# A change to a kernel

A Trainium2 kernel in raw Bass. Each change is traced through the code before it is run; then its result is given, and at the end why.

## The inputs

From the reference program:

~~~python
kernel_name = 'mk_gnn_resnorm_d2_gnn_r8_b22fe6'
~~~

The reference program's inputs, by name, type and shape:

~~~text
x: float32 [6250, 128]
src: int32 [200000]
dst: int32 [200000]
edge_attr_128: float32 [200000, 128]
L0_gnn_global_feats: float32 [256, 64]
L0_gnn_W: float32 [128, 320]
L1_gnn_W1: float32 [128, 128]
L1_gnn_b1: float32 [128]
L1_gnn_g1: float32 [128]
L1_gnn_bt1: float32 [128]
L1_gnn_We1: float32 [256, 128]
L1_gnn_be1: float32 [128]
L1_gnn_We2: float32 [128, 1]
L1_gnn_be2: float32 [1]
L1_gnn_Wn1: float32 [128, 128]
L1_gnn_bn1: float32 [128]
L1_gnn_Wn2: float32 [128, 1]
L1_gnn_bn2: float32 [1]
L1_gnn_Wg: float32 [256, 128]
L1_gnn_bg: float32 [128]
L1_gnn_g2: float32 [128]
L1_gnn_bt2: float32 [128]
~~~

## The kernel

This version passes the check below. Parts that the changes do not touch are left out, as marked.

~~~python
from contextlib import ExitStack
import concourse.bass as bass
from concourse import mybir
F32 = mybir.dt.float32
BF16 = mybir.dt.bfloat16
I32 = mybir.dt.int32
ALU = mybir.AluOpType
ACT = mybir.ActivationFunctionType
AX = mybir.AxisListType
DVE = mybir.EngineType.DVE
SP = mybir.EngineType.SP
P = 128
J = 4
CHUNK = P * J
W0 = 64
W = 40
PARTS = 3
# ... lines 18 to 22 left out
def gnn_pair(nc, n_nodes, n_edges, io):
    n_chunks = -(-n_edges // CHUNK)
    last_start = n_edges - CHUNK
    repeated = (n_chunks * CHUNK - n_edges) // J
    n_blocks = -(-n_nodes // P)
# ... lines 28 to 32 left out
    n_pairs = -(-n_chunks // 2)
    GB = 4
    n_groups = -(-n_blocks // GB)
    blocks_of = [min(GB, n_blocks - GB * g) for g in range(n_groups)]
# ... lines 37 to 42 left out
    with ctx:
        def sb(name, shape, dt=F32):
            return ctx.enter_context(nc.sbuf_tensor(name, shape, dt))
# ... lines 46 to 49 left out
        sums = sb("sums", [P, 2, columns])
        aggr = sums[:, 0, :]
        x_rows = sb("x_rows", [P, n_blocks, P])
        gathered = x_rows[:, :, :].rearrange("p b f -> p (b f)")[:, 0:G_SLOTS * J * 2 * P] \
            .rearrange("p (s j f) -> p s j f", s=G_SLOTS, j=J)
        x1_rows = sb("x1_rows", [P, n_blocks, P])
        h_cols = sb("h_cols", [P, padded])
        ring = sb("ring", [P, 21 * BANK])
        edge_ring = ring[:, 0:V_SLOTS * SUPER * J * P].rearrange("p (s c j f) -> p s c j f", s=V_SLOTS, c=SUPER, j=J)
        x1_flat = x1_rows[:, :, :].rearrange("p b f -> p (b f)")
        early = [0]
        def early_temp(cols):
            early[0] += cols
            assert early[0] <= n_blocks * P
            return x1_flat[:, early[0] - cols:early[0]]
# ... lines 65 to 77 left out
        widest = sb("widest", [1, 2])
        widest_i = sb("widest_i", [1, 1], I32)
        ident = sb("ident", [P, P])
        ident_b = sb("ident_b", [P, P], BF16)
        ones = sb("ones", [P, P])
        ones_b = sb("ones_b", [P, P], BF16)
        iota_i = sb("iota_i", [P, WP], I32)
        iota1_i = sb("iota1_i", [P, W0], I32)
        iota1 = sb("iota1", [P, W0])
        eps = sb("eps", [P, 1])
        w_node = sb("w_node", [P, P])
# ... lines 89 to 95 stand in the diff
        wg_h = sb("wg_h", [P, P])
        wg_a = sb("wg_a", [P, P])
# ... lines 98 to 107 stand in the diff
        pair_rows = sb("pair_rows", [P, 2, P])
        onehot3 = sb("onehot3", [P, 3, J, WP], BF16)
        onehot3_t = sb("onehot3_t", [WP, 2, J, P], BF16)
# ... lines 111 to 119 left out
        stats = sb("stats", [P, 2, GB, 6])
        moments = sb("moments", [P, 2, GB, 2])
        rstd = sb("rstd", [P, 2, GB])
# ... lines 123 to 128 stand in the diff
            at[0] += cols * depth
            a = a if dt == F32 else a.bitcast(dt)
            return a.rearrange("p (s c) -> p s c", s=depth)
        GC = GB * P
        pre = temp(GC)
        soft = temp(GC)
        y1 = temp(GC)
# ... lines 136 to 141 stand in the diff
        const_bank = bank[7]
        iota3_p = const_bank[:, 0:WP]
        iota1_p = const_bank[:, 128:128 + W]
        count_out = const_bank[:, 256:256 + n_blocks]
        names = {}
        def done(name):
            if name not in names:
                names[name] = sem("s_" + name)
            return names[name]
        def need(eng, name, n):
            if n >= 0:
                eng.wait_ge(done(name), n + 1)
        def loaded(eng, name, n=1):
            eng.wait_ge(done(name), 16 * n)
        def slot_uses(k, slots):
            return (n_groups - k + slots - 1) // slots
        def whole_blocks(g):
            return blocks_of[g] - (1 if g == n_groups - 1 and tail_nodes else 0)
        def out_dmas(k, end):
            return sum((whole_blocks(g) > 0) + (whole_blocks(g) < blocks_of[g]) for g in range(k, end, 2))
        def block_cols(g):
            return slice(g * GC, g * GC + blocks_of[g] * P)
# ... lines 164 to 182 left out
        XW_EVERY = 8
        def edge_sums(eng, out, values, hot):
            for j in range(J):
                last = eng.matmul(out, hot[:, j, :], values[:, j, :], start=(j == 0), stop=(j == J - 1), skip_group_check=True)
            return last
        def edge_counts(eng, out, hot):
            half = hot.bitcast(BF16).rearrange("p j (w t) -> p j w t", t=2)
            for j in range(J):
                last = eng.matmul(out, ones_b[:, :], half[:, j, :, 1], start=(j == 0), stop=(j == J - 1), skip_group_check=True)
# ... lines 192 to 198 left out
        def turn_onehot3(eng, out, hot):
            for j in range(J):
                last = eng.transpose(out[:, j, :], hot[:, j, :], ident_b[:, :])
            return last
        def dst_part(eng, out, hot_t, win):
            for j in range(J):
                last = eng.matmul(out[:, j, :], hot_t[:, j, :], win, start=True, stop=True, skip_group_check=True)
# ... lines 206 to 208 left out
        def edge_dots(eng, out, hid):
            for j in range(J):
                last = eng.scalar_tensor_tensor(hid[:, j, :], hid[:, j, :], 0.0, wide["we2"][:, :], ALU.max,
                                                ALU.mult, accum_out=out[:, j:j + 1])
            return last
        def weigh(eng, out, dst, wt):
            for j in range(J):
                last = eng.tensor_scalar(out[:, j, :], iota1_p, dst[:, j:j + 1], wt[:, j:j + 1], ALU.is_equal, ALU.mult)
            return last
        def weighted_sums(eng, out, rows_, hot):
            for j in range(J):
                last = eng.matmul(out, rows_[:, j, P:2 * P], hot[:, j, :], start=(j == 0), stop=(j == J - 1))
            return last
        def add_window(eng, table, start, width, part):
            return eng.tensor_tensor(table[..., bass.ds(start, width)], table[..., bass.ds(start, width)], part, ALU.add)
        def load_starts(table, c, engine):
            n = min(REGS, n_chunks - c)
            top = n_nodes - 1 if table is not start3_row else PARTS * (n_nodes - 1)
# ... lines 227 to 230 left out
        def further_windows(eng, layer, body):
            width = (W0, W)[layer]
            need(eng, "widest", 0)
# ... lines 234 to 245 left out
        def w1_bank(g):
            return bank[2 + 4 * (g % 2)]
        def turned(c):
            return bank[c % 2][0:WP, 0:J * P // 2].bitcast(BF16).rearrange("w (j e) -> w j e", j=J)
        def hidden(c):
            return bank[2 + c % 2][:, :].rearrange("p (j f) -> p j f", j=J)
        def window_out(c):
            return bank[4 + c % 2][:, 0:W]
        def pair_sums_of(c):
# ... lines 255 to 262 stand in the diff
            for g in range(row_groups):
                n = min(P, n_chunks - g * P)
                eng.dma_start(chunk_dst[0:n, g, :], io["dst_by_chunk"][g * P:g * P + n, :]).then_inc(done("chunk_dst"), 16)
# ... lines 266 to 278 left out
            need(eng, "pair_mm", n_pairs - 1)
            need(eng, "edge_row", 0)
            further_windows(eng, 0, far_edges)
            for g in range(n_groups):
                nb = blocks_of[g]
# ... lines 284 to 287 left out
                need(eng, "part2", g)
                eng.dma_start(dst_table[g * GC * PARTS:(g * GC + nb * P) * PARTS, :].rearrange("(b p s) f -> p b (s f)", p=P, s=PARTS),
                              dst_out[:, g % 2, 0:nb * PARTS * P].rearrange("p (b f) -> p b f", b=nb)).then_inc(done(f"dst_table{g % 2}"), 16)
            need(eng, "pad_rows", 0)
            eng.dma_start(dst_table[padded * PARTS:dst_rows * PARTS, :], pad_rows[:, :]).then_inc(done("dst_table_pad"), 16)
            loaded(eng, "dst_table_pad")
            for k in range(2):
                loaded(eng, f"dst_table{k}", slot_uses(k, 2))
# ... lines 296 to 319 left out
        def _(eng):
            eng.memset(ident[:, :], 0.0).then_inc(done("blank"), 1)
# ... lines 322 to 330 left out
            for m in (ident, ident_b):
                last = eng.affine_select(out=m[:, :], in_=m[:, :], compare_op=ALU.not_equal, fill=1.0, base=0,
                                         pattern=[[-1, P]], channel_multiplier=1)
            last.then_inc(done("constants"), 1)
# ... lines 335 to 340 left out
            eng.memset(sums[:, 1, :], 0.0).then_inc(done("zeroed"), 1)
            loaded(eng, "x_rows", 2 if tail_nodes else 1)
            eng.tensor_scalar(x_rows[:, :, :], x_rows[:, :, :], LN2, None, ALU.subtract).then_inc(done("x_less"), 1)
            need(eng, "x_less", 0)
            def residual(g):
                nb = blocks_of[g]
                need(eng, "soft_sum", g)
                y = y1[:, g % 2, 0:nb * P]
                xr = x_rows[:, g * GB:g * GB + nb, :].rearrange("p b f -> p (b f)")
                eng.tensor_tensor(y, y, xr, ALU.add).then_inc(done("res"), 1)
            def gain(g):
                nb = blocks_of[g]
                need(eng, "norm2", g)
                z = z1[:, g % 2, 0:nb * P].rearrange("p (b f) -> p b f", b=nb)
                eng.tensor_tensor(z, z, wide["g1"][:, :].unsqueeze(1).to_broadcast([P, nb, P]), ALU.mult).then_inc(done("gain"), 1)
                need(eng, "gain", g)
                eng.tensor_tensor(z, z, wide["bt1"][:, :].unsqueeze(1).to_broadcast([P, nb, P]), ALU.add).then_inc(done("offset"), 1)
            loaded(eng, "small", N_SMALL)
            run_stages(n_groups, [(2, residual), (NORM2_AT, gain)])
            loaded(eng, "lane_src")
            for k in range(min(SRC_SLOTS, n_groups)):
                loaded(eng, f"src_table{k}", slot_uses(k, SRC_SLOTS))
            need(eng, "res", n_groups - 1)
# ... lines 364 to 369 left out
            def far_gather(item, c, start, first):
                eng.wait_ge(done("far_src"), item)
                eng.tensor_tensor(far_token[:, :], far_src[:, :], far_src[:, :], ALU.add).then_inc(done("far_token"), 1)
                for j in range(J):
                    eng.indirect_dma_start(gathered[:, 0, j, :], None, src_table,
# ... lines 375 to 388 stand in the diff
                eng.dma_start(dst, src).then_inc(done("small"), 16)
            small = [
                (w_node[:, :], io["L0_W_t"][0:P, :]), (w_edge[:, :], io["L0_W_t"][P:2 * P, :]),
                (w_glob[:, :], io["L0_W_t"][2 * P:2 * P + 64, :]),
                (glob_col[:, :], io["L0_gnn_global_feats"][0:1, :].rearrange("a k -> k a")),
# ... lines 394 to 398 left out
                (bias[:, 0, :], io["L1_gnn_b1"].rearrange("(a k) -> a k", a=1).partition_broadcast(PARTS)),
                (bias[:, 1, :], io["L1_gnn_be1"].rearrange("(a k) -> a k", a=1).partition_broadcast(PARTS)),
                (wide["g1"][:, :], io["L1_gnn_g1"].rearrange("(a k) -> a k", a=1).partition_broadcast(P)),
                (wide["bt1"][:, :], io["L1_gnn_bt1"].rearrange("(a k) -> a k", a=1).partition_broadcast(P)),
                (wide["we2"][:, :], io["L1_gnn_We2"].rearrange("k a -> a k").partition_broadcast(P)),
                (wide["g2"][:, :], io["L1_gnn_g2"].rearrange("(a k) -> a k", a=1).partition_broadcast(P)),
                (wide["bt2"][:, :], io["L1_gnn_bt2"].rearrange("(a k) -> a k", a=1).partition_broadcast(P)),
            ]
            assert len(small) == N_SMALL
            for dst, src in small:
                load(dst, src)
            need(eng, "zeroed", 0)
            eng.dma_start(h_cols[:, 0:n_nodes], io["x_t"]).then_inc(done("x_cols"), 16)
            eng.dma_start(x_rows[:, 0:full_blocks, :], io["x"][0:full_blocks * P, :].rearrange("(b p) f -> p b f", p=P)).then_inc(done("x_rows"), 16)
            if tail_nodes:
                eng.dma_start(x_rows[0:tail_nodes, full_blocks, :], io["x"][full_blocks * P:n_nodes, :]).then_inc(done("x_rows"), 16)
            eng.dma_start(lane_src[:, :], io["src_by_lane"]).then_inc(done("lane_src"), 16)
            eng.preload_act_table_set("natural_log_exp_and_others")
            def xw_out(g):
                nb = blocks_of[g]
                need(eng, "xw_mm", g)
                eng.activation(x1_rows[:, g * GB:g * GB + nb, :].rearrange("p b f -> p (b f)"),
                               bank[4 + g % 2][:, 0:nb * P], ACT.Copy).then_inc(done("xw"), 1)
            for q in range(n_pairs):
                need(eng, "pair_mm", q)
                need(eng, "pair_turn", q - 2)
                r = pair_nodes(q)
                eng.activation(pair_rows[0:r, q % 2, :], bank[q % 2][0:r, 0:P], ACT.Copy).then_inc(done("pair_rows"), 1)
                if q and q % XW_EVERY == 0 and q // XW_EVERY <= n_groups:
                    xw_out(q // XW_EVERY - 1)
            for g in range(min((n_pairs - 1) // XW_EVERY, n_groups), n_groups):
                xw_out(g)
            def far_rows(item, c, start, first):
                eng.wait_ge(done("far_mm"), item)
                eng.activation(pair_rows[0:W0, 0, :], pair_sums_of(0), ACT.Copy).then_inc(done("far_rows"), 1)
            need(eng, "pair_turn", n_pairs - 1)
            further_windows(eng, 0, far_rows)
            def softplus(g):
                n = blocks_of[g] * P
                t = soft[:, g % 2, 0:n]
                need(eng, "pre", g)
                need(eng, "soft_sum", g - 2)
                eng.activation(t, pre[:, g % 2, 0:n], ACT.Abs).then_inc(done("act"), 1)
                eng.wait_ge(done("act"), 2 * g + 1)
                eng.activation(t, t, ACT.Exp, scale=-1.0).then_inc(done("act"), 1)
                eng.wait_ge(done("act"), 2 * g + 2)
                eng.activation(t, t, ACT.Ln, bias=1.0).then_inc(done("softlog"), 1)
            def inverse_std(g, ready, out, mom, name, freed):
                nb = blocks_of[g]
                need(eng, ready, g)
                need(eng, freed, g - 2)
                o = out[:, g % 2, 0:nb]
# ... lines 451 to 456 stand in the diff
                need(eng, "w1_mm", g - 2)
                eng.activation(x1_cols[:, g % 2, 0:n], bank[1][:, 0:n], ACT.Copy).then_inc(done("x1_cols"), 1)
            def relu(g):
                nb = blocks_of[g]
                need(eng, "offset", g)
                if g >= SRC_SLOTS:
                    loaded(eng, f"src_table{g % SRC_SLOTS}", g // SRC_SLOTS)
                o = src_out[:, g % SRC_SLOTS, 0:nb * 2 * P].rearrange("p (b f) -> p b f", b=nb)[:, :, P:2 * P]
                eng.activation(o, z1[:, g % 2, 0:nb * P].rearrange("p (b f) -> p b f", b=nb), ACT.Relu).then_inc(done("relu"), 1)
            def h_turned(g):
                n = blocks_of[g] * P
                need(eng, "h_turn", g)
                if g == 0:
                    need(eng, "xw_mm", n_groups - 1)
                eng.activation(h_cols[:, block_cols(g)], bank[3][:, 0:n], ACT.Copy).then_inc(done("h_cols"), 1)
            def src_rows(g):
                nb = blocks_of[g]
                need(eng, "src_mm", g)
                if g >= SRC_SLOTS:
                    loaded(eng, f"src_table{g % SRC_SLOTS}", g // SRC_SLOTS)
                o = src_out[:, g % SRC_SLOTS, 0:nb * 2 * P].rearrange("p (b f) -> p b f", b=nb)[:, :, 0:P]
                eng.activation(o, bank[4][:, 0:nb * P].rearrange("p (b f) -> p b f", b=nb), ACT.Copy).then_inc(done("src_rows"), 1)
            def part(g, k):
                return dst_out[:, g % 2, 0:blocks_of[g] * PARTS * P].rearrange("p (b s f) -> p b s f", s=PARTS, f=P)[:, :, k, :]
            def part0(g):
                nb = blocks_of[g]
                need(eng, "dst_mm", g)
                if g >= 2:
                    loaded(eng, f"dst_table{g % 2}", g // 2)
                eng.activation(part(g, 0), bank[5][:, 0:nb * P].rearrange("p (b f) -> p b f", b=nb), ACT.Copy).then_inc(done("part0"), 1)
            def part1(g):
                nb = blocks_of[g]
# ... lines 489 to 495 stand in the diff
            def hot_turned(c):
                need(eng, "hot_turn", c)
                need(eng, "hidden", c - 2)
                eng.activation(onehot3_t[:, c % 2, :, :], turned(c), ACT.Copy).then_inc(done("hot_t"), 1)
            def edge_weight(c):
                need(eng, "logit", c)
                need(eng, "weigh", c - 4)
                eng.activation(weight[:, c % 4, :], logit[:, c % 4, :], ACT.Sigmoid, bias=be2_all[:, 0:1]).then_inc(done("weight"), 1)
            run_stages(n_chunks, [(1, hot_turned), (3, edge_weight)])
            def far(item, c, start, first):
                eng.wait_ge(done("far_turn"), item)
                eng.activation(onehot3_t[:, 0, :, :], turned(0), ACT.Copy).then_inc(done("far_hot_t"), 1)
# ... lines 508 to 522 stand in the diff
            for g in range(row_groups):
                n = min(P, n_chunks - g * P)
                for k in range(2):
# ... lines 526 to 543 stand in the diff
                s = 2 * q // SUPER
                if 2 * q % SUPER == 0:
                    eng.wait_ge(edge_in[s % V_SLOTS], super_ready[s])
                need(eng, "hot", q)
# ... lines 548 to 561 stand in the diff
            for g in range(min(n_pairs // XW_EVERY, n_groups), n_groups):
                xw(g)
            def far_sums(item, c, start, first):
                eng.wait_ge(done("far_edges"), item * 16)
                eng.wait_ge(done("far_hot"), item)
# ... lines 567 to 581 stand in the diff
                    if turn:
                        last = eng.transpose(o, lhs(b), ident[:, :])
                    else:
                        last = eng.matmul(o, lhs(b), rhs, start=True, stop=added is None)
                        if added is not None:
                            last = eng.matmul(o, ones_b[0:PARTS, :], bias_parts[:, added, :], start=False, stop=True)
# ... lines 588 to 593 stand in the diff
                need(eng, "x1_cols", g - 1)
                per_block(g, bank[1], lambda b: x1_rows[:, g * GB + b, :], None, turn=True).then_inc(done("x1_turn"), 1)
            def w1_mm(g):
                need(eng, "x1_cols", g)
                need(eng, "norm2", g - 2)
                per_block(g, w1_bank(g), lambda b: x1_cols[:, g % 2, b * P:(b + 1) * P], w1[:, :], added=0).then_inc(done("w1_mm"), 1)
            def h_turn(g):
                need(eng, "relu", g)
                need(eng, "h_cols", g - 1)
                per_block(g, bank[3], lambda b: src_out[:, g % SRC_SLOTS, b * 2 * P + P:(b + 1) * 2 * P], None, turn=True).then_inc(done("h_turn"), 1)
            def table_mm(g):
                cols = lambda b: h_cols[:, (g * GB + b) * P:(g * GB + b + 1) * P]
                need(eng, "h_cols", g)
                need(eng, "src_rows", g - 1)
                per_block(g, bank[4], cols, we1_src[:, :]).then_inc(done("src_mm"), 1)
                need(eng, "rest", g - 1)
                per_block(g, bank[5], cols, we1_dst[:, :], added=1).then_inc(done("dst_mm"), 1)
            run_stages(n_groups, [(4, x1_turn), (5, w1_mm), (0, mean_mm), (NORM2_AT + 2, table_mm), (NORM2_AT + 1, h_turn)])
            need(eng, "rest", n_groups - 1)
            need(eng, "src_rows", n_groups - 1)
# ... lines 614 to 626 left out
            run_stages(n_chunks, [(0, hot_turn), (2, hidden_mm), (5, wsum)])
            def far(item, c, start, first):
# ... lines 629 to 631 left out
                eng.wait_ge(done("far_window"), item * 16)
                dst_part(eng, hidden(0), onehot3_t[:, 0, :, :], window[:, 0, :]).then_inc(done("far_hidden"), 1)
                eng.wait_ge(done("far_weigh"), item)
# ... lines 635 to 649 stand in the diff
            made = [0]
            def step(ins):
                made[0] += 1
                ins.then_inc(own, 1)
                eng.wait_ge(own, made[0])
            need(eng, "blank", 2)
            step(eng.tensor_copy(iota1[:, :], iota1_i[:, :]))
            eng.tensor_copy(iota3_p, iota_i[:, :])
            step(eng.tensor_copy(iota1_p, iota1_i[:, 0:W]))
            loaded(eng, "chunk_dst", row_groups)
            for g in range(row_groups):
                n = min(P, n_chunks - g * P)
                for k, op in enumerate((ALU.min, ALU.max)):
                    last = eng.tensor_reduce(extent[0:n, g, k:k + 1], chunk_dst[0:n, g, :], AX.X, op)
            last.then_inc(done("extent"), 1)
            need(eng, "extent", 0)
            need(eng, "constants", 0)
            for g in range(row_groups):
                n = min(P, n_chunks - g * P)
                for k in range(2):
                    if g:
                        eng.wait_ge(done("extent_mm"), 2 * (g - 1) + k + 1)
                    eng.tensor_scalar(diag[0:n, k, 0:n], ident[0:n, 0:n], extent[0:n, g, k:k + 1], None, ALU.mult).then_inc(done("diag"), 1)
            eng.wait_ge(done("extent_mm"), 2 * row_groups)
            low, high = bank[4][:, 0:n_chunks], bank[5][:, 0:n_chunks]
            eng.tensor_copy(starts[:, 0:n_chunks], low)
            eng.tensor_copy(start_row[0:1, 0:n_chunks], low[0:1, :])
            eng.tensor_scalar(start3_row[0:1, 0:n_chunks], low[32:33, :], float(PARTS), None, ALU.mult)
            step(eng.tensor_scalar(end_row[0:1, 0:n_chunks], high[64:65, :], 1.0, None, ALU.add))
            step(eng.tensor_tensor(reach[0:1, 0:n_chunks], high[0:1, :], starts[0:1, 0:n_chunks], ALU.subtract))
            step(eng.tensor_reduce(widest[0:1, 0:1], reach[0:1, 0:n_chunks], AX.X, ALU.max))
            eng.tensor_copy(widest_i[0:1, 0:1], widest[0:1, 0:1]).then_inc(done("widest"), 1)
            need(eng, "widest", 0)
            loaded(eng, "lane_dst_i")
            step(eng.tensor_copy(lane_dst[:, :, :], lane_dst_i[:, :, :]))
            step(eng.tensor_tensor(lane_dst[:, :, :], lane_dst[:, :, :],
                                   starts[:, 0:n_chunks].unsqueeze(2).to_broadcast([P, n_chunks, J]), ALU.subtract))
# ... lines 687 to 693 stand in the diff
            step(eng.tensor_tensor(bias_b[:, 2, :, :], bias_rest[:, :, :], bias_b[:, 1, :, :], ALU.subtract))
            step(eng.tensor_scalar(bias_parts[:, :, :], bias_b[:, 0, :, :], ident[0:PARTS, 0:1], None, ALU.mult))
            for k in range(1, PARTS):
                step(eng.scalar_tensor_tensor(bias_parts[:, :, :], bias_b[:, k, :, :], ident[0:PARTS, k:k + 1],
                                              bias_parts[:, :, :], ALU.mult, ALU.add))
            eng.sem_inc(done("bias_parts"), 1)
            need(eng, "zeroed", 0)
            regs = None
            def hot(q):
                need(eng, "pair_mm", q - 2)
                for c in range(2 * q, min(2 * q + 2, n_chunks)):
                    last = make_onehot(eng, onehot[:, c % 4, :, :], lane_dst[:, c, :])
                last.then_inc(done("hot"), 1)
            def acc(q):
                nonlocal regs
                need(eng, "pair_turn", q)
                for c in range(2 * q, min(2 * q + 2, n_chunks)):
                    if c % REGS == 0:
# ... lines 712 to 718 stand in the diff
                eng.drain()
                eng.tensor_scalar(shift[:, :], shift[:, :], float(width), None, ALU.add)
                eng.drain()
                eng.tensor_scalar(dst_out_, lane_dst[:, bass.ds(c, 1), :].rearrange("p a j -> p (a j)"), shift[:, 0:1], None, ALU.subtract)
                eng.drain()
            def far_sums(item, c, start, first):
                far_item(item, c, start, first, W0, far_dst[:, :])
                make_onehot(eng, onehot[:, 0, :, :], far_dst[:, :]).then_inc(done("far_hot"), 1)
                eng.wait_ge(done("far_turn0"), item)
                add_window(eng, sums[:, :, :], start, W0, pair_out(0)[:, :, 0, :]).then_inc(done("far_acc"), 1)
                eng.wait_ge(done("far_acc"), item + 1)
            need(eng, "acc", n_chunks - 1)
# ... lines 731 to 740 stand in the diff
                for b in range(blocks_of[g]):
                    k = g * GB + b
                    last = eng.scalar_tensor_tensor(pre[:, g % 2, b * P:(b + 1) * P], bank[0][:, b * P:(b + 1) * P],
                                                    inv_count[:, k:k + 1], x1_rows[:, k, :], ALU.mult, ALU.add)
                last.then_inc(done("pre"), 1)
            def soft_sum(g):
                nb = blocks_of[g]
                n = nb * P
                need(eng, "softlog", g)
                t = soft[:, g % 2, 0:n]
                need(eng, "norm1", g - 2)
                y = y1[:, g % 2, 0:n]
                eng.scalar_tensor_tensor(y, pre[:, g % 2, 0:n], 0.0, t, ALU.max, ALU.add).then_inc(done("soft_sum"), 1)
# ... lines 754 to 776 stand in the diff
            def norm2(g):
                need(eng, "rstd2", g)
                need(eng, "relu", g - 2)
                normalize(g, lambda b: z1[:, g % 2, b * P:(b + 1) * P], w1_bank(g), rstd2, moments2).then_inc(done("norm2"), 1)
            def rest_(g):
                nb = blocks_of[g]
                three = dst_out[:, g % 2, 0:nb * PARTS * P].rearrange("p (b s f) -> p b s f", s=PARTS, f=P)
                r = rest[:, g % 2, 0:nb * P].rearrange("p (b f) -> p b f", b=nb)
                need(eng, "part0", g)
                need(eng, "part2", g - 2)
                eng.tensor_tensor(r, bank[5][:, 0:nb * P].rearrange("p (b f) -> p b f", b=nb), three[:, :, 0, :], ALU.subtract).then_inc(done("rest"), 1)
            def part2(g):
                nb = blocks_of[g]
                three = dst_out[:, g % 2, 0:nb * PARTS * P].rearrange("p (b s f) -> p b s f", s=PARTS, f=P)
# ... lines 791 to 800 stand in the diff
                need(eng, "hidden", c)
                eng.wait_ge(gather_in[c % G_SLOTS], 16 * J * (c // G_SLOTS + 1))
                add_src_part(eng, hidden(c), gathered[:, c % G_SLOTS, :, :]).then_inc(done("hidden_sum"), 1)
# ... lines 804 to 811 left out
            def acc2(c):
                nonlocal regs
                if c % REGS == 0:
                    regs = load_starts(start_row, c, DVE)
                need(eng, "wsum", c)
# ... lines 817 to 822 stand in the diff
                eng.wait_ge(done("far_token"), item)
                eng.tensor_copy(far_src[:, :], lane_src[:, bass.ds(c * J, J)]).then_inc(done("far_src"), 1)
                eng.wait_ge(done("far_hidden"), item)
# ... lines 826 to 832 left out
                add_window(eng, aggr, start, W, window_out(0)).then_inc(done("far_acc2"), 1)
                eng.wait_ge(done("far_acc2"), item + 1)
            need(eng, "acc2", n_chunks - 1)
            eng.sem_inc(done("far_acc2"), 1)
# ... lines 837 to 874 stand in the diff
    for t in range(n + max(d for d, _ in stages)):
        for d, f in stages:
            if 0 <= t - d < n:
                f(t - d)
def kernel(**inputs):
# ... lines 880 to 895 left out
    for name in ("W1", "b1", "g1", "bt1", "We1", "be1", "We2", "be2", "Wg", "bg", "g2", "bt2"):
# ... lines 897 to 901 left out
    io["out"] = nc.dram_tensor("out_rows", (n_nodes, P), F32, kind="ExternalOutput").ap()
    gnn_pair(nc, n_nodes, n_edges, io)
    r = run_bass_kernel_spmd(nc, [{"in_" + k: np.ascontiguousarray(a) for k, a in arrays.items()}], core_ids=[0])
    return r.results[0]["out_rows"]
~~~

## The check

Each version is built for the chip and then run in the instruction-level simulator with its race detector on. The run must end, and the outputs must be finite and agree with the reference within bounds. A version can fail by a data race, a semaphore race, a deadlock, NaN or inf, wrong values, a read of memory that it has not written, or a refusal by the build. The simulator fills memory that was never written with NaN and refuses most reads of bytes that still belong to an earlier tile.

## Change 1, to the kernel above

~~~diff
--- before.py
+++ after.py
@@ -89,7 +89,7 @@
         w_edge = sb("w_edge", [P, P])
         w_glob = sb("w_glob", [64, P])
         glob_col = sb("glob_col", [64, 1])
-        glob = sb("glob", [64, P])
+        glob = sb("glob", [64, PARTS])
         w1 = sb("w1", [P, P])
         we1_src = sb("we1_src", [P, P])
         we1_dst = sb("we1_dst", [P, P])
@@ -98,10 +98,10 @@
         bg_col = sb("bg_col", [P, 1])
         be2_all = sb("be2_all", [P, 1])
         behind = ring[0:PARTS, V_SLOTS * SUPER * J * P:]
-        bias = behind[:, 0:2 * P].rearrange("p (v f) -> p v f", v=2)
-        bias_rest = behind[:, 2 * P:4 * P].rearrange("p (v f) -> p v f", v=2)
-        bias_b = behind[:, 4 * P:7 * P].bitcast(BF16).rearrange("p (k v f) -> p k v f", k=PARTS, v=2)
-        bias_parts = sb("bias_parts", [PARTS, 2, P], BF16)
+        bias = behind[:, 0:3 * P].rearrange("p (v f) -> p v f", v=3)
+        bias_rest = behind[:, 3 * P:6 * P].rearrange("p (v f) -> p v f", v=3)
+        bias_b = behind[:, 6 * P:6 * P + PARTS * 3 * P // 2].bitcast(BF16).rearrange("p (k v f) -> p k v f", k=PARTS, v=3)
+        bias_parts = sb("bias_parts", [PARTS, 3, P], BF16)
         inv_count = sb("inv_count", [P, n_blocks])
         wide = {n: sb(n + "_all", [P, P]) for n in ("g1", "bt1", "we2", "g2", "bt2")}
         onehot = sb("onehot", [P, 4, J, W0])
@@ -123,6 +123,7 @@
         stats2 = sb("stats2", [P, 2, GB, 6])
         moments2 = sb("moments2", [P, 2, GB, 2])
         rstd2 = sb("rstd2", [P, 2, GB])
+        offset = sb("offset", [P, 2, GB])
         at = [0]
         def temp(cols, dt=F32, depth=2):
             a = ring[:, at[0]:at[0] + cols * depth]
@@ -136,6 +137,11 @@
         x1_cols = temp(GC)
         z1 = temp(GC)
         rest = temp(GC)
+        assert n_blocks <= P
+        moments_all = rest[:, 0, 0:2 * n_blocks].rearrange("p (b t) -> p b t", t=2)
+        rstd_all = rest[:, 0, 2 * P:2 * P + n_blocks]
+        offset_all = rest[:, 0, 3 * P:3 * P + n_blocks]
+        mix_rows = x_rows
         src_out = temp(2 * GC, depth=SRC_SLOTS)
         dst_out = temp(GC * PARTS // 2, BF16)
         bank = [ctx.enter_context(nc.psum_tensor(f"bank{i}", [P, BANK], F32)) for i in range(8)]
@@ -255,8 +261,10 @@
             return bank[c // 2 % 2][c % 2 * W0:(c % 2 + 1) * W0, 0:P]
         def pair_nodes(q):
             return min(2, n_chunks - 2 * q) * W0
+        def pair_bank(q):
+            return bank[(2, 3, 6)[q % 3]]
         def pair_out(q):
-            return bank[2 + q % 2][:, 0:4 * W0].rearrange("p (t k w) -> p t k w", t=2, k=2)
+            return pair_bank(q)[:, 0:4 * W0].rearrange("p (t k w) -> p t k w", t=2, k=2)
         block = ctx.enter_context(nc.Block())
         @block.sync
         def _(eng):
@@ -375,14 +383,16 @@
                                            bass.IndirectOffsetOnAxis(ap=far_src[:, j:j + 1], axis=0)).then_inc(done("far_gather"), 16)
             need(eng, "wsum", n_chunks - 1)
             further_windows(eng, 1, far_gather)
-            def gain2(g):
+            need(eng, "acc2_all", 0)
+            for g in range(n_groups):
+                cols = block_cols(g)
+                need(eng, "mix", g - 2)
+                eng.tensor_tensor(soft[:, g % 2, 0:blocks_of[g] * P], aggr[:, cols], h_cols[:, cols], ALU.subtract).then_inc(done("apart"), 1)
+            for g in range(n_groups):
                 nb = blocks_of[g]
                 z = z1[:, g % 2, 0:nb * P].rearrange("p (b f) -> p b f", b=nb)
                 need(eng, "out_norm", g)
                 eng.tensor_tensor(z, z, wide["g2"][:, :].unsqueeze(1).to_broadcast([P, nb, P]), ALU.mult).then_inc(done("gain2"), 1)
-                need(eng, "gain2", g)
-                eng.tensor_tensor(z, z, wide["bt2"][:, :].unsqueeze(1).to_broadcast([P, nb, P]), ALU.add).then_inc(done("offset2"), 1)
-            run_stages(n_groups, [(0, gain2)])
         @block.scalar
         def _(eng):
             def load(dst, src):
@@ -451,6 +461,14 @@
                 eng.activation(o, mom[:, g % 2, 0:nb, 1], ACT.Ln, bias=eps[:, 0:1]).then_inc(done(name + "_ln"), 1)
                 need(eng, name + "_ln", g)
                 eng.activation(o, o, ACT.Exp, scale=-0.5).then_inc(done(name), 1)
+            def act_normalize(g, out, y, rs):
+                for b in range(blocks_of[g]):
+                    last = eng.activation(out(b), y[:, b * P:(b + 1) * P], ACT.Identity, bias=offset[:, g % 2, b:b + 1],
+                                          scale=rs[:, g % 2, b:b + 1])
+                return last
+            def norm1(g):
+                need(eng, "offset1", g)
+                act_normalize(g, lambda b: x1_rows[:, g * GB + b, :], y1[:, g % 2, :], rstd).then_inc(done("norm1"), 1)
             def x1_turned(g):
                 n = blocks_of[g] * P
                 need(eng, "x1_turn", g)
@@ -489,7 +507,7 @@
                 need(eng, "rest", g)
                 eng.activation(part(g, 1), rest[:, g % 2, 0:nb * P].rearrange("p (b f) -> p b f", b=nb), ACT.Copy).then_inc(done("part1"), 1)
             run_stages(n_groups, [
-                (NORM2_AT + 2, h_turned), (4, x1_turned), (1, softplus),
+                (4, norm1), (NORM2_AT + 2, h_turned), (4, x1_turned), (1, softplus),
                 (3, lambda g: inverse_std(g, "moments1", rstd, moments, "rstd1", "norm1")),
                 (NORM2_AT + 3, src_rows), (NORM2_AT + 3, part0), (NORM2_AT + 4, part1), (NORM2_AT + 1, relu),
                 (5, lambda g: inverse_std(g, "moments2", rstd2, moments2, "rstd2", "norm2"))])
@@ -508,15 +526,38 @@
                 eng.wait_ge(done("far_logit"), item)
                 eng.activation(weight[:, 0, :], logit[:, 0, :], ACT.Sigmoid, bias=be2_all[:, 0:1]).then_inc(done("far_weight"), 1)
             further_windows(eng, 1, far)
-            for g in range(n_groups):
+            def gate(g):
                 n = blocks_of[g] * P
                 need(eng, "gate_mm", g)
-                need(eng, "mix", g - 2)
+                need(eng, "mix_mul", g - 2)
                 eng.activation(pre[:, g % 2, 0:n], bank[g % 2][:, 0:n], ACT.Sigmoid, bias=bg_col[:, 0:1]).then_inc(done("gate"), 1)
+            def mix_out(g):
+                nb = blocks_of[g]
+                need(eng, "mix_turn", g)
+                eng.activation(mix_rows[:, g * GB:g * GB + nb, :].rearrange("p b f -> p (b f)"), bank[2 + g % 2][:, 0:nb * P],
+                               ACT.Copy).then_inc(done("mix_rows"), 1)
+            run_stages(n_groups, [(0, gate), (2, mix_out)])
             eng.preload_act_table_set("natural_log_exp_and_others")
+            need(eng, "moments3", n_groups - 1)
+            eng.activation(rstd_all, moments_all[:, :, 1], ACT.Ln, bias=eps[:, 0:1]).then_inc(done("rstd3_ln"), 1)
+            need(eng, "rstd3_ln", 0)
+            eng.activation(rstd_all, rstd_all, ACT.Exp, scale=-0.5).then_inc(done("rstd3"), 1)
+            need(eng, "offset3", 0)
+            def out_norm(g):
+                need(eng, "mix_rows", g)
+                need(eng, "res2", g - 2)
+                for b in range(blocks_of[g]):
+                    k = g * GB + b
+                    last = eng.activation(z1[:, g % 2, b * P:(b + 1) * P], mix_rows[:, k, :], ACT.Identity,
+                                          bias=offset_all[:, k:k + 1], scale=rstd_all[:, k:k + 1])
+                last.then_inc(done("out_norm"), 1)
+            def out_rows(g):
+                need(eng, "offset4", g)
+                if g >= 2:
+                    loaded(eng, f"out{g % 2}", out_dmas(g % 2, g))
+                act_normalize(g, lambda b: y1[:, g % 2, b * P:(b + 1) * P], x1_cols[:, g % 2, :], rstd2).then_inc(done("out_rows"), 1)
             run_stages(n_groups, [
-                (0, lambda g: inverse_std(g, "moments3", rstd, moments, "rstd3", "out_norm")),
-                (1, lambda g: inverse_std(g, "moments4", rstd2, moments2, "rstd4", "out_rows"))])
+                (0, out_norm), (2, lambda g: inverse_std(g, "moments4", rstd2, moments2, "rstd4", "out_rows")), (3, out_rows)])
         @block.tensor
         def _(eng):
             need(eng, "constants", 0)
@@ -526,18 +567,21 @@
                     need(eng, "diag", 2 * g + k)
                     eng.matmul(bank[4 + k][:, g * P:g * P + n], ones[0:n, :], diag[0:n, k, 0:n],
                                start=True, stop=True, skip_group_check=True).then_inc(done("extent_mm"), 1)
+            loaded(eng, "small", N_SMALL)
+            need(eng, "glob", 0)
+            eng.matmul(bank[4][0:PARTS, 0:P], glob[:, :], w_glob[:, :], start=True, stop=True,
+                       skip_group_check=True).then_inc(done("glob_mm"), 1)
             def xw(g):
                 nb = blocks_of[g]
                 if g == 0:
                     loaded(eng, "x_cols")
-                    need(eng, "glob", 0)
-                    need(eng, "widest", 0)
+                    need(eng, "bias_parts", 0)
                 need(eng, "xw", g - 2)
                 for b in range(nb):
                     o = bank[4 + g % 2][:, b * P:(b + 1) * P]
                     n0 = (g * GB + b) * P
                     eng.matmul(o, h_cols[:, n0:n0 + P], w_node[:, :], start=True, stop=False)
-                    last = eng.matmul(o, glob[:, :], w_glob[:, :], start=False, stop=True)
+                    last = eng.matmul(o, ones_b[0:PARTS, :], bias_parts[:, 2, :], start=False, stop=True)
                 last.then_inc(done("xw_mm"), 1)
             def pair_mm(q):
                 chunks = range(2 * q, min(2 * q + 2, n_chunks))
@@ -548,14 +592,14 @@
                 need(eng, "pair_rows", q - 2)
                 for c in chunks:
                     edge_sums(eng, pair_sums_of(c), edge_ring[:, s % V_SLOTS, c % SUPER, :, :], onehot[:, c % 4, :, :])
-                need(eng, "acc", 2 * (q - 2) + 1)
+                need(eng, "acc", 2 * (q - 3) + 1)
                 for c in chunks:
                     last = edge_counts(eng, pair_out(q)[:, 1, c % 2, :], onehot[:, c % 4, :, :])
                 last.then_inc(done("pair_mm"), 1)
             def pair_turn(q):
                 need(eng, "pair_rows", q)
                 r = pair_nodes(q)
-                eng.transpose(bank[2 + q % 2][:, 0:r], pair_rows[0:r, q % 2, :], ident[0:r, 0:r]).then_inc(done("pair_turn"), 1)
+                eng.transpose(pair_bank(q)[:, 0:r], pair_rows[0:r, q % 2, :], ident[0:r, 0:r]).then_inc(done("pair_turn"), 1)
                 if q % XW_EVERY == XW_EVERY - 1 and q // XW_EVERY < n_groups:
                     xw(q // XW_EVERY)
             run_stages(n_pairs, [(0, pair_mm), (1, pair_turn)])
@@ -567,15 +611,10 @@
                 edge_sums(eng, pair_sums_of(0), edge_ring[:, 0, 0, :, :], onehot[:, 0, :, :])
                 edge_counts(eng, pair_out(0)[:, 1, 0, :], onehot[:, 0, :, :]).then_inc(done("far_mm"), 1)
                 eng.wait_ge(done("far_rows"), item)
-                eng.transpose(bank[2][:, 0:P], pair_rows[:, 0, :], ident[:, :]).then_inc(done("far_turn0"), 1)
+                eng.transpose(pair_bank(0)[:, 0:P], pair_rows[:, 0, :], ident[:, :]).then_inc(done("far_turn0"), 1)
             need(eng, "acc", n_chunks - 1)
             further_windows(eng, 0, far_sums)
             need(eng, "acc_all", 0)
-            need(eng, "bias_parts", 0)
-            for b in range(n_blocks):
-                last = eng.matmul(count_out[:, b:b + 1], sums[0:1, 1, b * P:(b + 1) * P], ones[0:1, 0:1],
-                                  start=True, stop=True, skip_group_check=True)
-            last.then_inc(done("count_mm"), 1)
             def per_block(g, out, lhs, rhs, added=None, turn=False):
                 for b in range(blocks_of[g]):
                     o = out[:, b * P:(b + 1) * P]
@@ -588,6 +627,10 @@
                 return last
             def mean_mm(g):
                 need(eng, "pre", g - 1)
+                for b in range(g * GB, g * GB + blocks_of[g]):
+                    last = eng.matmul(count_out[:, b:b + 1], sums[0:1, 1, b * P:(b + 1) * P], ones[0:1, 0:1],
+                                      start=True, stop=True, skip_group_check=True)
+                last.then_inc(done("count_mm"), 1)
                 per_block(g, bank[0], lambda b: sums[:, 0, (g * GB + b) * P:(g * GB + b + 1) * P], w_edge[:, :]).then_inc(done("mean_mm"), 1)
             def x1_turn(g):
                 need(eng, "norm1", g)
@@ -635,15 +678,17 @@
                 weighted_sums(eng, window_out(0), gathered[:, 0, :, :], weighted[:, 0, :, :]).then_inc(done("far_wsum"), 1)
             further_windows(eng, 1, far)
             need(eng, "acc2_all", 0)
-            for g in range(n_groups):
+            def gate_mm(g):
                 n = blocks_of[g] * P
                 need(eng, "gate", g - 2)
                 eng.matmul(bank[g % 2][:, 0:n], wg_h[:, :], h_cols[:, block_cols(g)], start=True, stop=False)
                 eng.matmul(bank[g % 2][:, 0:n], wg_a[:, :], aggr[:, block_cols(g)], start=False, stop=True).then_inc(done("gate_mm"), 1)
-            for g in range(n_groups):
+            def mix_turn(g):
                 need(eng, "mix", g)
-                need(eng, "out_norm", g - 2)
+                need(eng, "mix_rows", g - 2)
+                need(eng, "moments3", g - 2)
                 per_block(g, bank[2 + g % 2], lambda b: aggr[:, (g * GB + b) * P:(g * GB + b + 1) * P], None, turn=True).then_inc(done("mix_turn"), 1)
+            run_stages(n_groups, [(0, gate_mm), (2, mix_turn)])
         @block.vector
         def _(eng):
             own = done("dve")
@@ -687,7 +732,9 @@
             if repeated:
                 step(eng.memset(lane_dst[0:repeated, n_chunks - 1, :], -1.0))
             loaded(eng, "small", N_SMALL)
-            eng.tensor_copy(glob[:, :], glob_col[:, 0:1].to_broadcast([64, P])).then_inc(done("glob"), 1)
+            eng.tensor_copy(glob[:, :], glob_col[:, 0:1].to_broadcast([64, PARTS])).then_inc(done("glob"), 1)
+            need(eng, "glob_mm", 0)
+            step(eng.tensor_copy(bias[:, 2, :], bank[4][0:PARTS, 0:P]))
             step(eng.tensor_copy(bias_b[:, 0, :, :], bias[:, :, :]))
             step(eng.tensor_tensor(bias_rest[:, :, :], bias[:, :, :], bias_b[:, 0, :, :], ALU.subtract))
             step(eng.tensor_copy(bias_b[:, 1, :, :], bias_rest[:, :, :]))
@@ -712,7 +759,7 @@
                         regs = load_starts(start_row, c, DVE)
                     need(eng, "acc", c - 1)
                     add_window(eng, sums[:, :, :], regs[c % REGS], W0, pair_out(q)[:, :, c % 2, :]).then_inc(done("acc"), 1)
-            run_stages(n_pairs, [(0, hot), (2, acc)])
+            run_stages(n_pairs, [(3, acc), (0, hot)])
             def far_item(item, c, start, first, width, dst_out_):
                 with eng.If(start < first + (width + 1)):
                     eng.memset(shift[:, :], 0.0).then_inc(done("far_new"), 1)
@@ -731,10 +778,11 @@
             eng.sem_inc(done("far_acc"), 1)
             further_windows(eng, 0, far_sums)
             eng.sem_inc(done("acc_all"), 1)
-            need(eng, "count_mm", 0)
-            step(eng.tensor_scalar(inv_count[:, :], count_out, 1.0, None, ALU.max))
-            step(eng.reciprocal(inv_count[:, :], inv_count[:, :]))
             def pre_(g):
+                need(eng, "count_mm", g)
+                some = slice(g * GB, g * GB + blocks_of[g])
+                step(eng.tensor_scalar(inv_count[:, some], count_out[:, some], 1.0, None, ALU.max))
+                step(eng.reciprocal(inv_count[:, some], inv_count[:, some]))
                 need(eng, "mean_mm", g)
                 need(eng, "xw", g)
                 need(eng, "soft_sum", g - 2)
@@ -754,23 +802,28 @@
             def moments1_(g):
                 need(eng, "res", g)
                 row_moments(g, y1[:, g % 2, :], stats, moments, "rstd1", "moments1")
-            def row_moments(g, y, st, mom, used, name):
-                nb = blocks_of[g]
-                need(eng, used, g - 2)
+            def bn_moments(g, y, st, out, name):
+                nb = blocks_of[g]
                 for b in range(nb):
                     last = eng.bn_stats(st[:, g % 2, b, :], y[:, b * P:(b + 1) * P])
                 last.then_inc(done(name + "_stats"), 1)
                 need(eng, name + "_stats", g)
                 for b in range(nb):
-                    last = eng.bn_aggr(mom[:, g % 2, b, :], st[:, g % 2, b, :])
+                    last = eng.bn_aggr(out[:, b, :], st[:, g % 2, b, :])
                 last.then_inc(done(name), 1)
+            def row_moments(g, y, st, mom, used, name):
+                need(eng, used, g - 2)
+                bn_moments(g, y, st, mom[:, g % 2, :, :], name)
             def normalize(g, out, y, rs, mom):
                 for b in range(blocks_of[g]):
                     last = eng.tensor_scalar(out(b), y[:, b * P:(b + 1) * P], mom[:, g % 2, b, 0:1], rs[:, g % 2, b:b + 1], ALU.subtract, ALU.mult)
                 return last
-            def norm1(g):
-                need(eng, "rstd1", g)
-                normalize(g, lambda b: x1_rows[:, g * GB + b, :], y1[:, g % 2, :], rstd, moments).then_inc(done("norm1"), 1)
+            def row_offset(g, mom, rs, ready, used, name):
+                nb = blocks_of[g]
+                need(eng, ready, g)
+                need(eng, used, g - 2)
+                eng.scalar_tensor_tensor(offset[:, g % 2, 0:nb], mom[:, g % 2, 0:nb, 0], -1.0, rs[:, g % 2, 0:nb],
+                                         ALU.mult, ALU.mult).then_inc(done(name), 1)
             def moments2_(g):
                 need(eng, "w1_mm", g)
                 row_moments(g, w1_bank(g), stats2, moments2, "rstd2", "moments2")
@@ -791,10 +844,17 @@
                 r = rest[:, g % 2, 0:nb * P].rearrange("p (b f) -> p b f", b=nb)
                 need(eng, "part1", g)
                 eng.tensor_tensor(three[:, :, 2, :], r, three[:, :, 1, :], ALU.subtract).then_inc(done("part2"), 1)
-            run_stages(n_groups, [(4, norm1), (1, pre_), (2, soft_sum), (3, moments1_), (NORM2_AT, norm2), (5, moments2_), (NORM2_AT + 3, rest_), (NORM2_AT + 4, part2)])
+            run_stages(n_groups, [(4, lambda g: row_offset(g, moments, rstd, "rstd1", "norm1", "offset1")), (1, pre_), (2, soft_sum), (3, moments1_), (NORM2_AT, norm2), (5, moments2_), (NORM2_AT + 3, rest_), (NORM2_AT + 4, part2)])
             need(eng, "mean_mm", n_groups - 1)
             step(eng.memset(aggr, 0.0))
+            def x1_offset(g):
+                nb = blocks_of[g]
+                need(eng, "x1_turn", g)
+                x = x1_rows[:, g * GB:g * GB + nb, :]
+                eng.tensor_tensor(x, x, wide["bt2"][:, :].unsqueeze(1).to_broadcast([P, nb, P]), ALU.add).then_inc(done("x1_offset"), 1)
             def hot3(c):
+                if c % XW_EVERY == XW_EVERY - 1 and c // XW_EVERY < n_groups:
+                    x1_offset(c // XW_EVERY)
                 need(eng, "hot_turn", c - 3)
                 make_onehot3(eng, onehot3[:, c % 3, :, :], lane_dst[:, c, :]).then_inc(done("hot3"), 1)
             def src_part(c):
@@ -817,6 +877,8 @@
                 need(eng, "acc2", c - 1)
                 add_window(eng, aggr, regs[c % REGS], W, window_out(c)).then_inc(done("acc2"), 1)
             run_stages(n_chunks, [(0, hot3), (4, weigh_), (3, src_part), (3, logits), (6, acc2)])
+            for g in range(min(n_chunks // XW_EVERY, n_groups), n_groups):
+                x1_offset(g)
             def far(item, c, start, first):
                 far_item(item, c, start, first, W, far_dst[:, :])
                 make_onehot3(eng, onehot3[:, 0, :, :], far_dst[:, :]).then_inc(done("far_hot3"), 1)
@@ -837,38 +899,32 @@
             eng.sem_inc(done("far_token"), 1)
             further_windows(eng, 1, far)
             eng.sem_inc(done("acc2_all"), 1)
-            for g in range(n_groups):
+            def mix(g):
                 cols = block_cols(g)
-                n = blocks_of[g] * P
-                d = soft[:, g % 2, 0:n]
-                need(eng, "gate_mm", g)
-                step(eng.tensor_tensor(d, aggr[:, cols], h_cols[:, cols], ALU.subtract))
+                d = soft[:, g % 2, 0:blocks_of[g] * P]
                 need(eng, "gate", g)
-                step(eng.tensor_tensor(d, d, pre[:, g % 2, 0:n], ALU.mult))
+                need(eng, "apart", g)
+                eng.tensor_tensor(d, d, pre[:, g % 2, 0:blocks_of[g] * P], ALU.mult).then_inc(done("mix_mul"), 1)
+                need(eng, "mix_mul", g)
                 eng.tensor_tensor(aggr[:, cols], d, h_cols[:, cols], ALU.add).then_inc(done("mix"), 1)
             def moments3(g):
                 need(eng, "mix_turn", g)
-                row_moments(g, bank[2 + g % 2], stats, moments, "rstd3", "moments3")
-            def out_norm(g):
-                need(eng, "rstd3", g)
-                need(eng, "offset2", g - 2)
-                need(eng, "res2", g - 2)
-                normalize(g, lambda b: z1[:, g % 2, b * P:(b + 1) * P], bank[2 + g % 2], rstd, moments).then_inc(done("out_norm"), 1)
+                bn_moments(g, bank[2 + g % 2], stats, moments_all[:, g * GB:g * GB + blocks_of[g], :], "moments3")
+            run_stages(n_groups, [(2, moments3), (1, mix)])
+            need(eng, "rstd3", 0)
+            eng.scalar_tensor_tensor(offset_all, moments_all[:, :, 0], -1.0, rstd_all, ALU.mult, ALU.mult).then_inc(done("offset3"), 1)
             def residual2(g):
                 nb = blocks_of[g]
                 n = nb * P
-                need(eng, "offset2", g)
+                need(eng, "gain2", g)
                 need(eng, "out_rows", g - 2)
+                need(eng, "x1_offset", g)
                 y = x1_cols[:, g % 2, 0:n]
                 eng.tensor_tensor(y, z1[:, g % 2, 0:n], x1_rows[:, g * GB:g * GB + nb, :].rearrange("p b f -> p (b f)"), ALU.add).then_inc(done("res2"), 1)
                 need(eng, "res2", g)
-                row_moments(g, y, stats2, moments2, "rstd4", "moments4")
-            def out_rows(g):
-                need(eng, "rstd4", g)
-                if g >= 2:
-                    loaded(eng, f"out{g % 2}", out_dmas(g % 2, g))
-                normalize(g, lambda b: y1[:, g % 2, b * P:(b + 1) * P], x1_cols[:, g % 2, :], rstd2, moments2).then_inc(done("out_rows"), 1)
-            run_stages(n_groups, [(0, moments3), (1, out_norm), (2, residual2), (3, out_rows)])
+                row_moments(g, y, stats2, moments2, "offset4", "moments4")
+            run_stages(n_groups, [
+                (1, residual2), (2, lambda g: row_offset(g, moments2, rstd2, "rstd4", "out_rows", "offset4"))])
 N_SMALL = 18
 NORM2_AT = 6
 def run_stages(n, stages):
~~~

### Trace

1. Hunks in order.
- `glob` shrinks to [64, PARTS]. `bias`, `bias_rest`, `bias_b`, `bias_parts` go from two to three vectors.
- New `offset`. `moments_all`, `rstd_all`, `offset_all` lie in `rest[:, 0]`; `mix_rows` is `x_rows`.
- `pair_bank` cycles banks 2, 3, 6.
- Pool takes the `aggr - h_cols` subtraction and keeps only the g2 multiply.
- ACT takes norm1, `mix_out`, `out_norm`, `out_rows`.
- PE adds `glob_mm`, moves counts into `mean_mm`, pipelines gate and mix turn.
- DVE: `acc` at delay 3, per-group counts, `bn_moments`, `row_offset`, `x1_offset`, new `mix` and tail.

2. Bias scratch. The old layout ends at 7·128 = 896 columns behind the edge ring; the new one ends at 768 + 3·3·128/2 = 1344. The ring has 21·512 = 10752 columns. The old fit allows `V_SLOTS * SUPER` up to 19; 18 would leave 1536, 19 only 1024. The constants are left out. `2 * q % SUPER == 0` gates each super-chunk by pairs, so an even SUPER is implied, and the product cannot then be 19. The growth fits. The bitcast gives 576·2 = 1152 = 3·3·128 elements.

3. Global vector. `bank[4][0:PARTS, 0:P]` is glob (64×3) transposed times w_glob: three equal rows. DVE waits `glob_mm`, copies to `bias[:, 2, :]`, splits it in three bf16 parts, and `ident[0:PARTS, k:k + 1]` keeps part k on row k. The ones matmul over K=3 adds them back, as for the other biases. Is bank 4 still being read by DVE as `low`? The `glob` copy comes after the stepped extent work on DVE, so PE's `need(eng, "glob", 0)` covers it. `xw` waits `bias_parts`, after both `low`/`high` and the bank 4 copy. Deadlock? DVE needs `glob_mm`; PE needs `small` (ACT DMAs issued before its first printed wait) and `glob`, and has already issued the extent matmuls. No cycle.

4. Three pair banks. Pair 0→2, 1→3, 2→6, 3→2. `pair_mm(3)` waits `acc` index 1, value 2: both chunks of pair 0. Last trips are alike, since only the final pair can be single. DVE tick t runs `acc(t-3)` then `hot(t)`. `hot(t)` needs `pair_mm(t-2)`, which frees onehot slots of chunks 2t-4, 2t-3 (mod 4). `acc(t-3)` needs `pair_turn(t-3)`, PE tick t-2, whose waits on these two DVE stages are `hot` up to t-2 and `acc` up to pair t-5, both in earlier DVE ticks. No cycle. Bank 6 is next written by `w1_mm(1)`, after `acc_all`. The far path uses `pair_bank(0)` on both sides, bank 2.

5. Counts. `mean_mm(g)` writes `count_out` in bank 7 after `pre` g-1. `pre_(g)` reads those columns under `count_mm` g in stepped operations, before incrementing `pre`. So PE's write for g+1 cannot meet DVE's read for g. The iota values in bank 7 are other columns, and their DVE reads are either before `acc_all` or after the last `mean_mm`. Bits cleared by a start do not clear data, as the Trainium skill's PSUM page states.

6. Layer norm 1 on ACT. `offset[:, g % 2]` = -mean·rstd, then `y*rstd + offset`: the same result, and scale and bias are legal [P,1] operands. Tick t: DVE `row_offset(t-4)` needs `rstd1` from ACT tick t-1; ACT `norm1(t-4)` follows; PE `x1_turn(t-4)`, then ACT `x1_turned(t-4)`. At t=4, g=0 needs only `rstd1` 0 from tick 3. `soft_sum(t-2)` needs `norm1(t-4)`, first in ACT's tick; PE `w1_mm(t-5)` needs `x1_cols` from tick t-1. No loop. Does `moments1(g)` overwrite a mean before `row_offset(g-2)` reads it? At tick g+2 `soft_sum(g)` waits `norm1(g-2)`, which waited `offset1(g-2)`; the `moments1(g)` write is at g+3. It closes, at the last group too.

7. `x1_offset` adds bt2 after `x1_turn(g)`, so the transpose has read the unshifted row. Chunks 7, 15, ... do k = 0, 1, ...; the trailing loop starts at min(n_chunks//8, n_groups). Each group is shifted once, and `residual2` waits it.

8. Gate and mix. Pool's subtraction waits `acc2_all`, and `mix` g-2 for the soft slot. DVE `mix(g)` waits `gate` and `apart`; gate implies PE has read aggr. ACT `gate(g)` waits `mix_mul` g-2 before reusing `pre`. Ticks: PE `gate_mm(t)`, `mix_turn(t-2)`; DVE `moments3(t-2)`, `mix(t-1)`; ACT `gate(t)`, `mix_out(t-2)`. `mix_turn(t-2)` needs `mix(t-2)` from tick t-1, plus `mix_rows` and `moments3` of t-4 from tick t-2. No deadlock, and PE does not overwrite bank 2+g%2 before both readers finish.

9. Do the two readers collide? `mix_out(g)` on ACT and `moments3(g)` on DVE both wait only `mix_turn` g and both read bank 2+g%2. The Trainium skill's PSUM page says that read against read on one bank and quadrant raises a collision on the chip. Nothing in the printed lines orders them, so this is a real chip hazard and does not close. In terms of stored values the accesses are both reads, so neither changes what the other obtains under ordering by bytes; whether the detector counts a read pair as a bank conflict is not shown.

10. Scratch aliases. `mix_rows` overwrites `gathered`, but `mix_out` follows `mix_turn`, behind `acc2_all`, after the gather reads. `rest` was last read by `part1` and `part2`, long before. Columns 0:2n, 256.., 384.. stay disjoint with n_blocks ≤ 128. Each moment is written by `bn_aggr` before `moments3` n_groups-1 releases Ln; `offset_all` waits `rstd3`, and ACT waits `offset3`.

11. Tail. `out_norm(g)` reuses z1 after `res2` g-2; Pool's `gain2` follows `out_norm`; `residual2` waits `gain2`, `x1_offset`, and `out_rows` g-2 for x1_cols. `moments4` waits `offset4` g-2, issued by DVE one tick earlier, so no self-deadlock. ACT tick u: `out_norm(u)` needs `res2(u-2)`; `inverse_std(u-2)` needs `moments4(u-2)`; `out_rows(u-3)` needs `offset4(u-3)`, all from DVE tick u-1. DVE `residual2(u-1)` needs `out_rows(u-3)`. No cycle. y1 is reused only after its output DMA, by `loaded(eng, f"out{g % 2}", ...)`. Nothing waits the removed `offset2` in the printed lines.

12. Weighing: writes, reads and slots all close; the arithmetic is the same norm regrouped. The one open finding is step 9, two concurrent reads of one PSUM bank, certain to be unordered but harmless to bytes. The riskiest new access otherwise is `mix_rows` over `gathered`, closed by `need(eng, "acc2_all", 0)` on PE ahead of `mix_turn`. The forecast is a pass, with a bank conflict at step 9 as the main alternative.

Verdict before the run: it passes the check (chance of passing: 66 in 100).

### Result

The version failed with a data race.

~~~text
PsumBankConflict: PSUM bank conflict (core 0): Activation READ(bank2) and the earlier DVE READ(bank2) both use PSUM bank 2, partitions 0-31, and nothing orders them: the earlier instruction is DVE instruction #5513 and engine Activation is only synchronized with DVE instructions through #5509.
Prior Instruction I-40596 : DVE BNStats out=[dt.float32@stats_set+18:[[48, 128], [1, 6]]] in=[dt.float32@bank2_set+384:[[512, 128], [1, 128]]]  update:S[s_moments3_stats]++1
Current Instruction I-12602 : ACT Activation wait:S[s_mix_turn]>=1 out=[dt.float32@x_rows_set:[[6272, 128], [1, 512]]] in=[dt.float32@bank2_set:[[512, 128], [1, 512]], 0, 1, 0] func=ActivationFunctionType.Copy  update:S[s_mix_rows]++1
~~~

## Trying a fix

Step 9 found this: DVE #5513 is the `BNStats` of `moments3`, the Activation is `mix_out`, both on bank2, with DVE known only through #5509. One reader must wait. `moments3_stats` already counts the finished DVE bank reads, so `mix_out` can wait on it without holding `bn_aggr`.

~~~diff
--- before.py
+++ after.py
@@ -535,4 +535,5 @@
                 nb = blocks_of[g]
                 need(eng, "mix_turn", g)
+                need(eng, "moments3_stats", g)
                 eng.activation(mix_rows[:, g * GB:g * GB + nb, :].rearrange("p b f -> p (b f)"), bank[2 + g % 2][:, 0:nb * P],
                                ACT.Copy).then_inc(done("mix_rows"), 1)
~~~

The last `bn_stats` of a group increments `moments3_stats`, so the copy starts after every DVE read of that bank. `mix_turn` for g+2 already waits both readers. The new wait closes no cycle: `moments3(g)` needs `mix_turn` g, which needs `mix` g and the readers of g-2, never `mix_rows` g. The remaining risk is a fault in the tail, which the stopped run had not reached. Chance of passing: 85 in 100.

The patched version passed the check.

The run confirms that the added wait clears the bank conflict without a deadlock, though the patched version was not run on a chip. The patch cures the fault: ACT's copy now starts after DVE's last `bn_stats` on that bank. It gives up the overlap of those two reads, while `bn_aggr` may still run beside the copy. A wait for `mix_rows` g in `moments3` is another place to order the pair.

## Why change 1 failed

The Trainium skill's PSUM page gives the deciding rule: two engines on one bank and quadrant must be ordered, reads against reads included. It reports ScalarE-read with VectorE-read raising the error on 20 of 20 executes, with readers mostly getting wrong data, so an overlap of these two reads is a fault on a chip.

Before the change, `moments3` and `out_norm` both ran on DVE, so each of these banks had one reading engine.

The trace in hindsight. Step 9 found the exact pair and quoted the right rule, then discounted it: "neither changes what the other obtains under ordering by bytes" and "whether the detector counts a read pair as a bank conflict is not shown". Step 12 repeated this as "harmless to bytes" and forecast a pass.

The first does not hold on a chip, where colliding readers mostly get wrong data. The second is true of the printed check, which names data races but not bank conflicts; the run's result counts the read pair as a data race. Ahead of their bank reads, `mix_out` and `moments3` each wait only for `mix_turn`, and the earlier wait of `gate` for `mix_mul` reaches DVE only before `moments3`, so the printed lines show the hazard before any run.

Step 8 checked that PE waits for both readers but did not ask there whether the readers were ordered with each other. The patched version passed with that one order added, so the check showed no second fault behind it. The column counts in step 2 (1536 and 1024 left, 1344 needed) hold on recount.

To carry over. When a change moves a consumer of a PSUM bank to another engine, or adds one there, look for a wait between the readers as well as between each reader and the writer. A read pair of ScalarE and VectorE on one bank and quadrant is a conflict when nothing orders the two.
